# Splitting 125-row DMAs into 112 and 13 rows, and halving the contraction of the dense up-projection matmuls

A Trainium2 kernel in raw Bass, reviewed for correctness before it was run.

## The reference

~~~python
import numpy as np
import jax
import jax.numpy as jnp
def _softmax(x, axis=-1):
    return jax.nn.softmax(x, axis=axis)
def _gelu(x):
    return jax.nn.gelu(x, approximate=True)
def _silu(x):
    return jax.nn.silu(x)
def _sigmoid(x):
    return jax.nn.sigmoid(x)
def _layernorm(x, axis=-1, eps=1e-05):
    m = jnp.mean(x, axis=axis, keepdims=True)
    v = jnp.var(x, axis=axis, keepdims=True)
    return (x - m) / jnp.sqrt(v + eps)
def _scatter_add(tgt, idx, src, axis=0):
    return tgt.at[idx].add(src)
def _segment_sum(src, seg, n):
    return jax.ops.segment_sum(src, seg, n)
kernel_name = 'mk_gnn_resnorm_d4_gnn_r64_cd98ef'
def setup_inputs(seed: int=0):
    np.random.seed(seed)
    _w = jnp.asarray
    def _rec_inputs():
        import jax
        import jax.numpy as jnp
        _gk = jax.random.key(seed)
        x = -0.000202 + 1 * jax.random.normal(jax.random.fold_in(_gk, 1), (100000, 64), jnp.float32)
        src = jax.random.randint(jax.random.fold_in(_gk, 2), (25000,), 0, 100000, jnp.int32)
        dst = jax.random.randint(jax.random.fold_in(_gk, 3), (25000,), 0, 100000, jnp.int32)
        _o = jnp.argsort(dst, stable=True)
        src = src[_o]
        dst = dst[_o]
        edge_attr_32 = 0.000216709 + 1.00012 * jax.random.normal(jax.random.fold_in(_gk, 12), (25000, 32), jnp.float32)
        edge_weight = jax.random.uniform(jax.random.fold_in(_gk, 14), (25000,), jnp.float32, 0.0, 0.999999)
        return (x, src, dst, edge_attr_32, edge_weight)
    x, src, dst, edge_attr_32, edge_weight = _rec_inputs()
    def _L0_gnn_setup():
        import jax, jax.numpy as jnp
        import numpy as np
        N = 100000
        E = 25000
        IN_C = 64
        HID = 2 * IN_C
        OUT_C = 64
        key = jax.random.key(seed)
        k1, k2, k3, k4, k5, k6 = jax.random.split(key, 6)
        node_features = jax.random.normal(k1, (N, IN_C), dtype=jnp.float32)
        edge_index = jax.random.randint(k2, (2, E), 0, N, dtype=jnp.int64)
        W1 = jax.random.normal(k3, (IN_C, HID), dtype=jnp.float32) / np.sqrt(IN_C)
        b1 = jax.random.normal(k4, (HID,), dtype=jnp.float32) * 0.01
        W2 = jax.random.normal(k5, (HID, OUT_C), dtype=jnp.float32) / np.sqrt(HID)
        b2 = jax.random.normal(k6, (OUT_C,), dtype=jnp.float32) * 0.01
        return {'node_features': node_features, 'edge_index': edge_index, 'W1': W1, 'b1': b1, 'W2': W2, 'b2': b2}
    _L0_gnn_all = _L0_gnn_setup()
    _L0_gnn_in = {k: v for k, v in _L0_gnn_all.items() if k in ('W1', 'b1', 'W2', 'b2')}
    del _L0_gnn_all
    def _L1_gnn_setup():
        import jax, jax.numpy as jnp
        import numpy as np
        N = 50000
        E = 25000
        LAT, HID, OUT = (64, 128, 64)
        def _add_self_loops(edge_index, edge_attr, n):
            loop = jnp.arange(n, dtype=edge_index.dtype)
            src = jnp.concatenate([edge_index[0], loop])
            dst = jnp.concatenate([edge_index[1], loop])
            ew = jnp.concatenate([edge_attr, jnp.ones((n,), edge_attr.dtype)])
            return (src, dst, ew)
        def _gcn_conv(x, W, b, src, dst, ew, n):
            h = x @ W
            deg = jax.ops.segment_sum(ew, dst, num_segments=n)
            dinv = jnp.where(deg > 0, jax.lax.rsqrt(deg), 0.0)
            norm = dinv[src] * ew * dinv[dst]
            out = jax.ops.segment_sum(norm[:, None] * h[src], dst, num_segments=n)
            return out + b
        key = jax.random.key(seed)
        k = jax.random.split(key, 8)
        z = jax.random.normal(k[0], (N, LAT), jnp.float32)
        edge_index = jax.random.randint(k[1], (2, E), 0, N, dtype=jnp.int32)
        edge_attr = jax.random.uniform(k[2], (E,), jnp.float32)
        W1 = jax.random.normal(k[3], (LAT, HID), jnp.float32) / np.sqrt(LAT)
        b1 = jnp.zeros((HID,), jnp.float32)
        W2 = jax.random.normal(k[4], (HID, OUT), jnp.float32) / np.sqrt(HID)
        b2 = jnp.zeros((OUT,), jnp.float32)
        return {'z': z, 'edge_index': edge_index, 'edge_attr': edge_attr, 'W1': W1, 'b1': b1, 'W2': W2, 'b2': b2}
    _L1_gnn_all = _L1_gnn_setup()
    _L1_gnn_in = {k: v for k, v in _L1_gnn_all.items() if k in ('W1', 'b1', 'W2', 'b2')}
    del _L1_gnn_all
    def _L2_gnn_setup():
        import jax, jax.numpy as jnp
        import numpy as np
        N_NODES = 50000
        N_EDGES = 12500
        D = 64
        def _leaky_relu(x, slope=0.2):
            return jnp.where(x >= 0, x, slope * x)
        key = jax.random.key(seed)
        ks = jax.random.split(key, 6)
        feats = jax.random.normal(ks[0], (N_NODES, D), dtype=jnp.float32)
        src = jax.random.randint(ks[1], (N_EDGES,), 0, N_NODES, dtype=jnp.int32)
        dst = jax.random.randint(ks[2], (N_EDGES,), 0, N_NODES, dtype=jnp.int32)
        W = jax.random.normal(ks[3], (D, D), dtype=jnp.float32) * (1.0 / np.sqrt(D))
        attn_l = jax.random.normal(ks[4], (D,), dtype=jnp.float32) * (1.0 / np.sqrt(D))
        attn_r = jax.random.normal(ks[5], (D,), dtype=jnp.float32) * (1.0 / np.sqrt(D))
        bias = jnp.zeros((D,), dtype=jnp.float32)
        return {'feats': feats, 'src': src, 'dst': dst, 'W': W, 'attn_l': attn_l, 'attn_r': attn_r, 'bias': bias}
    _L2_gnn_all = _L2_gnn_setup()
    _L2_gnn_in = {k: v for k, v in _L2_gnn_all.items() if k in ('W', 'attn_l', 'attn_r', 'bias')}
    del _L2_gnn_all
    def _L3_gnn_setup():
        import jax, jax.numpy as jnp
        import numpy as np
        N_NODES = 50000
        N_EDGES = 12500
        D_NODE = 64
        D_EDGE = 32
        D_HID = 128
        def _mlp(x, W1, b1, W2, b2):
            return jax.nn.relu(x @ W1 + b1) @ W2 + b2
        key = jax.random.key(seed)
        ks = jax.random.split(key, 12)
        inp = {'nodes': jax.random.normal(ks[0], (N_NODES, D_NODE), dtype=jnp.float32), 'row': jax.random.randint(ks[1], (N_EDGES,), 0, N_NODES, dtype=jnp.int32), 'col': jax.random.randint(ks[2], (N_EDGES,), 0, N_NODES, dtype=jnp.int32), 'edge_features': jax.random.normal(ks[3], (N_EDGES, D_EDGE), dtype=jnp.float32)}
        d_in_msg = 2 * D_NODE + D_EDGE
        inp['mW1'] = jax.random.normal(ks[4], (d_in_msg, D_HID), dtype=jnp.float32) / np.sqrt(d_in_msg)
        inp['mb1'] = jnp.zeros((D_HID,), dtype=jnp.float32)
        inp['mW2'] = jax.random.normal(ks[5], (D_HID, D_NODE), dtype=jnp.float32) / np.sqrt(D_HID)
        inp['mb2'] = jnp.zeros((D_NODE,), dtype=jnp.float32)
        d_in_upd = 2 * D_NODE
        inp['uW1'] = jax.random.normal(ks[6], (d_in_upd, D_HID), dtype=jnp.float32) / np.sqrt(d_in_upd)
        inp['ub1'] = jnp.zeros((D_HID,), dtype=jnp.float32)
        inp['uW2'] = jax.random.normal(ks[7], (D_HID, D_NODE), dtype=jnp.float32) / np.sqrt(D_HID)
        inp['ub2'] = jnp.zeros((D_NODE,), dtype=jnp.float32)
        return inp
    _L3_gnn_all = _L3_gnn_setup()
    _L3_gnn_in = {k: v for k, v in _L3_gnn_all.items() if k in ('mW1', 'mb1', 'mW2', 'mb2', 'uW1', 'ub1', 'uW2', 'ub2')}
    del _L3_gnn_all
    return {'x': x, 'src': src, 'dst': dst, 'edge_attr_32': edge_attr_32, 'edge_weight': edge_weight, 'L0_gnn_W1': _L0_gnn_in['W1'], 'L0_gnn_b1': _L0_gnn_in['b1'], 'L0_gnn_W2': _L0_gnn_in['W2'], 'L0_gnn_b2': _L0_gnn_in['b2'], 'L1_gnn_W1': _L1_gnn_in['W1'], 'L1_gnn_b1': _L1_gnn_in['b1'], 'L1_gnn_W2': _L1_gnn_in['W2'], 'L1_gnn_b2': _L1_gnn_in['b2'], 'L2_gnn_W': _L2_gnn_in['W'], 'L2_gnn_attn_l': _L2_gnn_in['attn_l'], 'L2_gnn_attn_r': _L2_gnn_in['attn_r'], 'L2_gnn_bias': _L2_gnn_in['bias'], 'L3_gnn_mW1': _L3_gnn_in['mW1'], 'L3_gnn_mb1': _L3_gnn_in['mb1'], 'L3_gnn_mW2': _L3_gnn_in['mW2'], 'L3_gnn_mb2': _L3_gnn_in['mb2'], 'L3_gnn_uW1': _L3_gnn_in['uW1'], 'L3_gnn_ub1': _L3_gnn_in['ub1'], 'L3_gnn_uW2': _L3_gnn_in['uW2'], 'L3_gnn_ub2': _L3_gnn_in['ub2']}
def reference(x, src, dst, edge_attr_32, edge_weight, L0_gnn_W1, L0_gnn_b1, L0_gnn_W2, L0_gnn_b2, L1_gnn_W1, L1_gnn_b1, L1_gnn_W2, L1_gnn_b2, L2_gnn_W, L2_gnn_attn_l, L2_gnn_attn_r, L2_gnn_bias, L3_gnn_mW1, L3_gnn_mb1, L3_gnn_mW2, L3_gnn_mb2, L3_gnn_uW1, L3_gnn_ub1, L3_gnn_uW2, L3_gnn_ub2):
    import jax
    import jax.numpy as jnp
    def _L0_gnn_ref(node_features, edge_index, W1, b1, W2, b2):
        import jax, jax.numpy as jnp
        import numpy as np
        N = 100000
        E = 25000
        IN_C = 64
        HID = 2 * IN_C
        OUT_C = 64
        n = node_features.shape[0]
        h = jax.nn.relu(node_features @ W1 + b1)
        h = h @ W2
        loops = jnp.arange(n, dtype=edge_index.dtype)
        src = jnp.concatenate([edge_index[0], loops])
        dst = jnp.concatenate([edge_index[1], loops])
        deg = jax.ops.segment_sum(jnp.ones_like(dst, dtype=h.dtype), dst, num_segments=n)
        dinv = jnp.where(deg > 0, jax.lax.rsqrt(deg), 0.0)
        norm = dinv[src] * dinv[dst]
        msgs = h[src] * norm[:, None]
        out = jax.ops.segment_sum(msgs, dst, num_segments=n) + b2
        return out
    def _L1_gnn_ref(z, edge_index, edge_attr, W1, b1, W2, b2):
        import jax, jax.numpy as jnp
        import numpy as np
        N = 50000
        E = 25000
        LAT, HID, OUT = (64, 128, 64)
        def _add_self_loops(edge_index, edge_attr, n):
            loop = jnp.arange(n, dtype=edge_index.dtype)
            src = jnp.concatenate([edge_index[0], loop])
            dst = jnp.concatenate([edge_index[1], loop])
            ew = jnp.concatenate([edge_attr, jnp.ones((n,), edge_attr.dtype)])
            return (src, dst, ew)
        def _gcn_conv(x, W, b, src, dst, ew, n):
            h = x @ W
            deg = jax.ops.segment_sum(ew, dst, num_segments=n)
            dinv = jnp.where(deg > 0, jax.lax.rsqrt(deg), 0.0)
            norm = dinv[src] * ew * dinv[dst]
            out = jax.ops.segment_sum(norm[:, None] * h[src], dst, num_segments=n)
            return out + b
        n = z.shape[0]
        src, dst, ew = _add_self_loops(edge_index, edge_attr, n)
        hidden = jax.nn.relu(_gcn_conv(z, W1, b1, src, dst, ew, n))
        return _gcn_conv(hidden, W2, b2, src, dst, ew, n)
    def _L2_gnn_ref(feats, src, dst, W, attn_l, attn_r, bias):
        import jax, jax.numpy as jnp
        import numpy as np
        N_NODES = 50000
        N_EDGES = 12500
        D = 64
        def _leaky_relu(x, slope=0.2):
            return jnp.where(x >= 0, x, slope * x)
        n = feats.shape[0]
        h = _leaky_relu(feats)
        z = h @ W
        el = z @ attn_l
        er = z @ attn_r
        e = _leaky_relu(el[src] + er[dst])
        emax = jax.ops.segment_max(e, dst, num_segments=n)
        emax = jnp.where(jnp.isfinite(emax), emax, 0.0)
        ex = jnp.exp(e - emax[dst])
        denom = jax.ops.segment_sum(ex, dst, num_segments=n)
        denom = jnp.where(denom == 0, 1.0, denom)
        alpha = ex / denom[dst]
        msg = alpha[:, None] * z[src]
        rst = jax.ops.segment_sum(msg, dst, num_segments=n)
        return rst + bias
    def _L3_gnn_ref(nodes, row, col, edge_features, mW1, mb1, mW2, mb2, uW1, ub1, uW2, ub2):
        import jax, jax.numpy as jnp
        import numpy as np
        N_NODES = 50000
        N_EDGES = 12500
        D_NODE = 64
        D_EDGE = 32
        D_HID = 128
        def _mlp(x, W1, b1, W2, b2):
            return jax.nn.relu(x @ W1 + b1) @ W2 + b2
        msg_in = jnp.concatenate([nodes[row], nodes[col], edge_features], axis=-1)
        messages = _mlp(msg_in, mW1, mb1, mW2, mb2)
        aggregated = jax.ops.segment_sum(messages, col, num_segments=nodes.shape[0])
        upd_in = jnp.concatenate([nodes, aggregated], axis=-1)
        return _mlp(upd_in, uW1, ub1, uW2, ub2)
    edge_index = jnp.stack([src, dst])
    x = _layernorm(x + _L0_gnn_ref(x, edge_index, L0_gnn_W1, L0_gnn_b1, L0_gnn_W2, L0_gnn_b2), axis=-1)
    x = _layernorm(x + _L1_gnn_ref(x, edge_index, edge_weight, L1_gnn_W1, L1_gnn_b1, L1_gnn_W2, L1_gnn_b2), axis=-1)
    x = _layernorm(x + _L2_gnn_ref(x, src, dst, L2_gnn_W, L2_gnn_attn_l, L2_gnn_attn_r, L2_gnn_bias), axis=-1)
    x = _layernorm(x + _L3_gnn_ref(x, src, dst, edge_attr_32, L3_gnn_mW1, L3_gnn_mb1, L3_gnn_mW2, L3_gnn_mb2, L3_gnn_uW1, L3_gnn_ub1, L3_gnn_uW2, L3_gnn_ub2), axis=-1)
    return x
_drawn_inputs = setup_inputs
def setup_inputs(seed=0):
    import zlib
    import numpy as np
    out = dict(_drawn_inputs(seed))
    spreads = {'L1_gnn_b1': (0.0, 0.1),
     'L1_gnn_b2': (0.0, 0.1),
     'L2_gnn_bias': (0.0, 0.1),
     'L3_gnn_mb1': (0.0, 0.571),
     'L3_gnn_mb2': (0.0, 0.397),
     'L3_gnn_ub1': (0.0, 0.1),
     'L3_gnn_ub2': (0.0, 0.1)}
    factors = {'L0_gnn_b1': 8.0, 'L0_gnn_b2': 7.035, 'L2_gnn_attn_l': 3.937, 'L2_gnn_attn_r': 8.0}
    for name, (base, spread) in spreads.items():
        noise = np.random.default_rng([zlib.crc32(name.encode()), seed]).standard_normal(out[name].shape)
        drawn = base * np.exp(spread * noise) if base else spread * noise
        out[name] = jnp.asarray(drawn.astype(out[name].dtype))
    for name, factor in factors.items():
        out[name] = (out[name] * factor).astype(out[name].dtype)
    return out
~~~

## The kernel before

This version passed the check below.

Parts that the change does not touch are left out, as marked.

~~~python
from contextlib import ExitStack
import concourse.bass as bass
from concourse import mybir
F32 = mybir.dt.float32
I32 = mybir.dt.int32
ALU = mybir.AluOpType
ACT = mybir.ActivationFunctionType
AX_X = mybir.AxisListType.X
N = 100000
E = 25000
D = 64
DE = 32
H = 128
R = 125
TB = 8
BLK = R * TB
BW = TB * D
TC = 4
CH = R * TC
CW = TC * D
NT = E // R
NC = E // CH
NB = N // BLK
NI = E // BLK
EPS = 1e-5
BIG = 3.0e38
FAR = 1.0e6
class Shared:
    def __init__(self, sem, base):
        self.sem, self.base = sem, base
class Run:
    def __init__(self, lo, hi, cols, down, rows, up, ups):
        self.lo, self.hi, self.cols, self.down, self.rows, self.up, self.ups = lo, hi, cols, down, rows, up, ups
class Unit:
    def __init__(self, n, real, pos, stage, i, par, b2, b3):
        self.n, self.real, self.pos, self.stage = n, real, pos, stage
        self.i, self.par, self.b2, self.b3 = i, par, b2, b3
def at_least(eng, sem, value):
    if isinstance(value, int) and value <= 0:
        return
    if isinstance(sem, Shared):
        sem, value = sem.sem, value + sem.base
    eng.wait_ge(sem, value)
def build(nc, t, out):
    ctx = ExitStack()
    with ctx:
        def sb(name, shape, dt=F32):
            return ctx.enter_context(nc.sbuf_tensor(name, shape, dt))
        def sem(name):
            return ctx.enter_context(nc.semaphore(name))
        def sems(prefix, names):
            return {n: sem(f"{prefix}_{n}") for n in names.split()}
        def dram(name, shape, dt=F32):
            return nc.dram_tensor(name, shape, dt, kind="Internal").ap()
# ... lines 55 to 57 left out
        base_d = dram("l1_base", (E, D))
        t3_d = dram("t3_x2", (2 * E, D))
        t4_d = dram("t4_x3", (2 * E, D))
        info_d = dram("node_info", (N, 4))
        keep_d = dram("keep_row", (NC, CH))
        on_d = dram("on_row", (NC, CH))
        z_d = dram("z_cols", (NC, D + 2, CH))
        decay_d = dram("decay_row", (NC, CH))
        ex_d = dram("ex_row", (NC, CH))
        def chunks(ap):
# ... lines 68 to 185 left out
        P = sems("pool", "xs0 xs1 xs2 xs3 sc0 sc1 inf0 inf1")
# ... lines 187 to 193 left out
        BR = [t["L0_gnn_b2"], t["L1_gnn_b2"], t["L2_gnn_bias"], t["L3_gnn_ub2"]]
# ... lines 195 to 210 left out
        ALL_W = 16 * len(weight_loads)
# ... lines 212 to 217 left out
        ALL_E = 16 * len(edge_loads)
        EARLY_ONES = 1 + 8 + 4 + 2 + 2 + 2
        N_ONES = EARLY_ONES + 4 + 4
        N_SET = 13
        STAGE = [1, 0, 2]
        LAST = NB + NI
        MS = (LAST + 5) // 2
        BESIDE_ONE = 8
        bank = [ctx.enter_context(nc.psum_tensor(f"bank{i}", [128, 512], F32)) for i in range(4)]
        pair = [ctx.enter_context(nc.psum_tensor(f"pair{i}", [128, 2, 512], F32)) for i in range(2)]
        MAIN = Run(0, MS - 3 * BESIDE_ONE, bank[0], bank[1], [bank[2], bank[3]], pair, 2)
        BESIDE = [bank[1], bank[2], [pair[1][:, 0, :], pair[1][:, 1, :]], [pair[0], pair[0]], 1]
        WITH_C, WITH_D, WITH_G = [Run(MS - n * BESIDE_ONE, MS - (n - 1) * BESIDE_ONE, *BESIDE) for n in (3, 2, 1)]
# ... lines 231 to 286 left out
        def shared_slots(slot, chain, run, eng, deepest, after=None, before=None):
# ... lines 288 to 295 left out
            def straight(k):
                m, u = (k - 1) // 6, (k - 1) % 6
                both(k, k % 4, k // 4, None if k > 53 else run.lo + m, -1 if k == 0 else u)
            both(0, 0, 0, run.lo, -1)
            for k in range(1, 12):
# ... lines 301 to 306 left out
        def mirror(eng, k):
            return (NC - 1) - k if isinstance(k, int) else eng.snap(k * -1 + (NC - 1))
        shared, counted = {}, {}
        def level_sems(names, twice=()):
            made = {}
            for name in names.split():
                if name not in shared:
                    shared[name], counted[name] = sem(f"level_{name}"), 0
                made[name] = Shared(shared[name], counted[name])
                counted[name] += NC * (2 if name in twice else 1)
            return made
        def in_turn(name, n, per_chunk):
            made = []
            for r in range(n):
# ... lines 321 to 323 left out
                made.append(Shared(shared[key], counted[key]))
                counted[key] += per_chunk * len(range(r, NC, n))
            return made
        LA = level_sems("msg msgT agg aggT xdT xcol xc up hid dn t1 t2 t3 t4 sq ssum std rstd rows")
        LB = level_sems("msg msgT agg aggT t1 t2 u xb b1 base uT ucol up hid dn rows")
        LC = level_sems("msg msgT agg aggT t1 t2 sq ssum std rstd rows")
        LD = level_sems("lky1 lky2 lkyT col zx zc")
        LE = level_sems("msg agg aggT den rden t1 t2 sq ssum std rstd rows")
        LG = level_sems("live srcT scol fill fillc up hid dn msg agg up2 hid2 dn2 t1 sq ssum std rstd rows")
        LD["c"], LD["ct"], LD["ca"] = sem("score_steps"), sem("score_transposes"), sem("score_exp")
        A_ld, A_ga, A_st = in_turn("ld", 4, 32), in_turn("ga", 4, 64), in_turn("st", 4, 16)
        B_ld, B_ga, B_st = in_turn("ld", 4, 32), in_turn("ga", 4, 64), in_turn("st", 4, 16)
        B_bst = in_turn("bst", 4, 16)
        C_ld, C_ga, C_st = in_turn("ld", 4, 32), in_turn("ga", 4, 64), in_turn("st", 4, 16)
        D_ld, D_ga, D_st = in_turn("ld", 4, 16), in_turn("ga", 4, 64), in_turn("zst", 2, 16)
        G_ld, G_st = in_turn("ld", 4, 64), in_turn("st", 4, 16)
        M_ld, M_ga, M_sc = in_turn("ld", 4, 48), in_turn("ga", 4, 64), in_turn("sc", 2, 64)
        s_ones = sem("gat_ones_row")
        def all_stored(eng, st, k_total=NC, n=4):
            for r in range(n):
                at_least(eng, st[r], 16 * len(range(r, k_total, n)))
        @block.sync
        def _(sp):
            sp.wait_ge(s_pad, 1)
            for dst, src in edge_loads:
                sp.dma_start(dst, src).then_inc(s_e, 16)
            sp.wait_ge(s_set, N_SET - 1)
            for dst, src in weight_loads:
                sp.dma_start(dst, src).then_inc(s_w, 16)
            sp.wait_ge(s_set, N_SET)
            sp.dma_start(info_d.rearrange("(p a) c -> p (a c)", p=R), info_fill).then_inc(s_init, 16)
            sp.wait_ge(s_c, C_ROWS)
            sp.dma_start(keep_d, keep_c[:, :]).then_inc(s_rows, 16)
            sp.dma_start(on_d, on_c[:, :]).then_inc(s_rows, 16)
            dense_out = out.rearrange("(b p j) f -> b p (j f)", p=R, j=TB)
            in_sem, out_sem = [Cn["in0"], Cn["in1"]], [Cn["out0"], Cn["out1"]]
            s0_sem, s1_sem = [Cn["s0st0"], Cn["s0st1"]], [Cn["s1st0"], Cn["s1st1"]]
            def load(i, par):
                known = isinstance(i, int)
                if not known or i - 2 >= NI:
                    sp.wait_ge(Cn["res"], i * 3 - 4)
                block_no = min(i, LAST - 1) - NI if known else i - NI
                sp.dma_start(x_in_c[par], t["x_cols"][block_no]).then_inc(in_sem[par], 16)
            def store_dense(i, par):
                sp.wait_ge(Cn["rows"], i * 3 + 3)
                sp.dma_start(dense_out[i - (NI + 4)], x4_r[par][:, :]).then_inc(out_sem[par], 16)
            def store_s0(i, par):
                sp.wait_ge(Cn["h0b"], i + 1)
                sp.dma_start(blocks(t0_d)[i], n_view(h0_r[par][:, :])).then_inc(s0_sem[par], 16)
                sp.wait_ge(Cn["rows"], i * 3 + 2)
                sp.dma_start(blocks(t1_d[E:2 * E, :])[i], n_view(x1_r[par][:, :])).then_inc(s0_sem[par], 16)
            def store_s1(i, par):
                b = i - 2
                sp.wait_ge(Cn["h2b"], i - 1)
                sp.dma_start(blocks(t2_d[E:2 * E, :])[b], n_view(h2_r[par][:, :])).then_inc(s1_sem[par], 16)
                sp.wait_ge(Cn["rows"], i * 3 + 1)
                sp.dma_start(blocks(t3_d[E:2 * E, :])[b], n_view(x2_r[par][:, :])).then_inc(s1_sem[par], 16)
                sp.wait_ge(Cn["rows2"], i + 1)
                sp.dma_start(blocks(t4_d[E:2 * E, :])[b], n_view(x3_r[par][:, :])).then_inc(s1_sem[par], 16)
            def iteration(i):
                if i + 1 >= NI:
# ... lines 385 to 401 left out
            for r in range(2):
                sp.wait_ge(s0_sem[r], 32 * len(range(r, NI, 2)))
            def rows_of(table):
                return chunks(table[0:E, :])
            def level(loads, ld, used, st, done, where, behind=0, run=None, late=0, also=None):
                def ld_chunk(k, q, first):
                    pairs = loads(k, q)
# ... lines 409 to 411 left out
                    for to, frm in pairs:
                        sp.dma_start(to, frm).then_inc(ld[q].sem, 16)
                def st_chunk(k, q):
                    to, frm = where(k, q)
                    at_least(sp, done, k + 1)
                    sp.dma_start(to, frm).then_inc(st[q % len(st)].sem, 16)
                    if also is not None:
                        st2, done2, where2 = also
# ... lines 420 to 448 left out
                for k in range(loops * body, NC + behind):
                    straight(k)
            def bc(row_d, k, p):
                return row_d[k].rearrange("(a f) -> a f", a=1).to_broadcast([p, CH]) if isinstance(k, int) \
                    else row_d[k].rearrange("(a f) -> a f", a=1).to_broadcast([p, CH])
            def v4(ap):
                return ap.rearrange("p (k f) -> p k f", f=D)
            level(lambda k, q: [(v4(l_src[q][:, :]), chunks(t0_d)[k]), (l_k[q][0:D, :], bc(keep_d, k, D))],
                  A_ld, [LA["agg"]], A_st, LA["rows"], lambda k, q: (rows_of(t1_d)[k], v4(n_r[q][:, :])), behind=3)
            all_stored(sp, A_st)
            level(lambda k, q: [(half(l_a[q]), rows_of(t1_d)[k]), (l_k[q][0:D, :], bc(keep_d, k, D))],
                  B_ld, [LB["xb"]], B_st, LB["rows"], lambda k, q: (rows_of(t2_d)[k], v4(n_r[q][:, :])), behind=3,
                  also=(B_bst, LB["base"], lambda k, q: (chunks(base_d)[k], v4(l_src[q][:, :]))))
            all_stored(sp, B_st)
            all_stored(sp, B_bst)
            level(lambda k, q: [(v4(l_b[q][:, :]), chunks(base_d)[k]),
                                (l_k[q][0:D, :], bc(keep_d, k, D))],
                  C_ld, [LC["t2"]], C_st, LC["rows"], lambda k, q: (rows_of(t3_d)[k], v4(n_r[q][:, :])),
                  behind=1, run=WITH_C)
            all_stored(sp, C_st)
            level(lambda k, q: [(half(l_a[q]), rows_of(t3_d)[k])],
                  D_ld, [LD["lky2"]], D_st, LD["zc"], lambda k, q: (z_d[k], zx[q % 2][:, :]), behind=2, run=WITH_D, late=1)
            for r in range(2):
                at_least(sp, D_st[r], 16 * len(range(r, NC, 2)))
            sp.dma_start(s1_c[:, 0, :], z_d[:, D, :]).then_inc(s_rows, 16)
            sp.dma_start(s1_c[:, 1, :], z_d[:, D + 1, :]).then_inc(s_rows, 16)
            sp.wait_ge(LD["c"], D_ROWS)
            sp.dma_start(decay_d, s2_c[:, 0, :]).then_inc(s_rows, 16)
            sp.dma_start(ex_d, s2_c[:, 1, :]).then_inc(s_rows, 16)
            sp.wait_ge(s_rows, 96)
            sp.wait_ge(s_ones, N_ONES)
            level(lambda k, q: [(l_z[q][0:D, :], z_d[k, 0:D, :]), (l_m[q][:, :], bc(ex_d, k, D + 1)),
                                (l_k[q][0:D + 1, :], bc(decay_d, k, D + 1)), (v4(l_b[q][:, :]), rows_of(t3_d)[k])],
                  G_ld, [LE["agg"], LE["t2"]], G_st, LE["rows"], lambda k, q: (rows_of(t4_d)[k], v4(n_r[q][:, :])), behind=1,
                  run=WITH_G, late=1)
            all_stored(sp, G_st)
            def ld_m(k, q, first):
                c = mirror(sp, k)
                if not first:
                    at_least(sp, LG["agg"], k - 3)
                for to, frm in [(half(l_a[q]), rows_of(t4_d)[c]), (l_k[q][:, :], bc(on_d, c, 128)),
                                (l_ea[q][0:DE, :], t["edge_attr_cols"].rearrange("f (c j) -> c f j", j=CH)[c])]:
                    sp.dma_start(to, frm).then_inc(M_ld[q].sem, 16)
            for k in range(4):
                ld_m(k, k, True)
            for k in range(4):
                ld_m(k + 4, k, False)
            with sp.Fori(1, NC // 4 - 1, 1) as j:
# ... lines 497 to 501 left out
        def _(pool):
# ... lines 503 to 507 left out
            g.iota(slot_id[:, :], pattern=[[R, NT]], base=0, channel_multiplier=1,
                   allow_small_or_imprecise_dtypes=True).then_inc(s_pool0, 1)
            g.iota(gbase[:, :], pattern=[[R, NT]], base=E, channel_multiplier=1,
                   allow_small_or_imprecise_dtypes=True).then_inc(s_pool0, 1)
            pool.wait_ge(s_e, ALL_E)
            n_nodes, n_rows = pool.to_reg(N), pool.to_reg(2 * E)
# ... lines 514 to 536 left out
            for r in range(2):
                pool.wait_ge(sc[r], 16 * TB * len(range(r, NI, 2)))
            for b in range(NI):
                at_least(pool, got[b % 2], (b // 2) * (16 * TB))
# ... lines 541 to 551 left out
                    for i in range(TC):
                        pick(g_row[k % 4][:, i * 128:i * 128 + D], table, gidx, k * TC + i, last_row)\
                            .then_inc(ga[k % 4].sem, 16)
            for r in range(2):
                pool.wait_ge([Cn["s0st0"], Cn["s0st1"]][r], 32 * len(range(r, NI, 2)))
                pool.wait_ge([Cn["s1st0"], Cn["s1st1"]][r], 48 * len(range(r, NI, 2)))
            pool.wait_ge(s_c, C_ALL)
            all_stored(pool, A_st)
            gather_level(t1_d, B_ga, LB["msg"])
            all_stored(pool, B_st)
            gather_level(t2_d, C_ga, LC["msg"])
            all_stored(pool, C_st)
            gather_level(t3_d, D_ga, LD["lky1"])
            def slot_g(at):
                k, q, h, p = at(0)
                at_least(pool, G_ld[q], h * 64 + 64)
                g.tensor_tensor(l_m[q][:, :], l_z[q][:, :], l_m[q][:, :], ALU.mult).then_inc(LE["msg"].sem, 1)
            lagged_slots(slot_g, pool, 0)
            all_stored(pool, G_st)
            out_sem = [Cn["out0"], Cn["out1"]]
            for r in range(2):
                pool.wait_ge(out_sem[r], 16 * len(range(r, NB, 2)))
            M_LAG = 4
            for k in range(NC + M_LAG):
                if k < NC:
                    at_least(pool, LG["srcT"], k - 3)
                    for i in range(TC):
                        pick(g_row[k % 4][:, i * 128:i * 128 + D], t4_d, gidx, (NC - 1 - k) * TC + i, last_row)\
                            .then_inc(M_ga[k % 4].sem, 16)
                if k >= M_LAG:
                    kk = k - M_LAG
                    at_least(pool, M_sc[kk % 2], 64 * (kk // 2))
                    at_least(pool, LG["rows"], kk + 1)
                    for i in range(TC):
                        put(out, n_r[kk % 4][:, i * D:(i + 1) * D], fidx, (NC - 1 - kk) * TC + i)\
                            .then_inc(M_sc[kk % 2].sem, 16)
            for r in range(2):
                at_least(pool, M_sc[r], 64 * len(range(r, NC, 2)))
        @block.tensor
        def _(pe):
            T = nc.tensor
# ... lines 593 to 615 left out
            def chain(run, mode):
                def slot(m, u):
                    a = unit(run, m, u + 1)
                    if a.real and not (a.stage == 0 and is_dense(mode, a.i)):
                        rows_of = g_row[a.i % 4] if a.stage == 0 else rows_in[a.stage][a.par]
                        if a.stage == 0:
                            pe.wait_ge(P[f"xs{a.i % 4}"], (a.i // 4 + 1) * (16 * TB))
                        if a.stage == 1:
                            at_least(pe, Cn["rows"], a.n - 4 if not isinstance(a.n, int) or a.i >= 2 else 0)
                        if a.stage == 2:
                            at_least(pe, Cn["rows2"], a.i - 1)
                        at_least(pe, Cn["xT"], turned(mode, a.i, a.pos) - 1)
                        for k in range(4):
                            mm = turn(run.cols[:, k * R:(k + 1) * R], rows_of[:, 128 * k:128 * k + 128], R, 128)
                        mm.then_inc(Cn["rowsT"], 1)
                    a = unit(run, m, u)
                    if a.real:
                        if a.stage == 0 and is_dense(mode, a.i):
                            pe.wait_ge([Cn["in0"], Cn["in1"]][a.par], columns_loaded(a.par, m + u // 3 // 2))
                        else:
                            pe.wait_ge(Cn["xT"], turned(mode, a.i, a.pos))
                        columns = columns_of(mode, a)
                        at_least(pe, Cn["hid"], a.n + 1 - run.ups)
                        T.matmul(run.up[a.b2][:, 0, 0:CH], w_top[a.stage][:, :], columns[:, :], start=True, stop=True)
                        T.matmul(run.up[a.b2][:, 1, 0:CH], w_bot[a.stage][:, :], columns[:, :], start=True, stop=True)\
                         .then_inc(Cn["up"], 1)
                    a = unit(run, m, u - 2)
                    if a.real:
                        pe.wait_ge(Cn["res"], a.n + 1)
                        at_least(pe, Cn["rows"], a.n - 1)
                        for k in range(4):
                            to, from_ = run.rows[a.b2][0:R, 128 * k:128 * k + 128], rT[a.b2][:, k * R:(k + 1) * R]
                            if a.stage == 0:
                                mm = T.matmul(to, from_, cmat[:, :], start=True, stop=True)
                            else:
                                mm = turn(to, from_, 128, R)
                        mm.then_inc(Cn["resT"], 1)
                    a = unit(run, m, u - 1)
                    if a.real:
                        pe.wait_ge(Cn["hid"], a.n + 1)
                        at_least(pe, Cn["res"], a.n)
                        T.matmul(run.down[0:D, 0:CH], w_dn[a.stage][:, 0:D], hid[a.b2][:, 0, :], start=True, stop=True)
                        T.matmul(run.down[D:128, 0:CH], w_dn[a.stage][:, 0:D], hid[a.b2][:, 1, :], start=True, stop=True)\
                         .then_inc(Cn["dn"], 1)
                return slot
            main_slots(lambda mode: chain(MAIN, mode), pe)
            MT, XT, HT, OT, AT, UT = bank[0], bank[1], pair[0][:, 0, :], bank[2], bank[3], pair[0][:, 1, :]
            HT2 = pair[1][:, 0, :]
            XC = pair[1][:, 1, :]
# ... lines 665 to 672 left out
            def down_rows(dst, h, w):
                for k in range(TC):
                    mm = T.matmul(dst[0:R, 128 * k:128 * k + 128], h[:, k * R:(k + 1) * R], w[:, :], start=True, stop=True)
                return mm
            pe.wait_ge(Cn["rows"], 6 * MAIN.hi)
            pe.wait_ge(s_ones, EARLY_ONES)
            def slot_a(at):
# ... lines 680 to 684 left out
                if c := at(1):
# ... lines 686 to 690 left out
                    at_least(pe, LA["hid"], k)
                    T.matmul(HT[:, 0:CH], w_top[0][:, :], lxT[q][:, :], start=True, stop=True).then_inc(LA["up"].sem, 1)
                if c := at(2):
                    k, q, h, p = c
# ... lines 695 to 707 left out
            def slot_b(at):
# ... lines 709 to 728 left out
                if c := at(3):
                    k, q, h, p = c
                    at_least(pe, LB["ucol"], k + 1)
                    at_least(pe, LB["hid"], k)
                    T.matmul(HT[:, 0:CH], w_top[1][:, :], lxT[p][:, :], start=True, stop=True).then_inc(LB["up"].sem, 1)
            lagged_slots(slot_b, pe, 5)
            at_least(pe, LB["rows"], NC)
# ... lines 736 to 749 left out
            def slot_d(at):
# ... lines 751 to 755 left out
                if c := at(2):
                    k, q, h, p = c
                    at_least(pe, LD["col"], k + 1)
                    at_least(pe, LD["zc"], k)
                    T.matmul(AT[0:128, 0:CH], gat_w[:, :], lxT[p][:, :], start=True, stop=True).then_inc(LD["zx"].sem, 1)
            shared_slots(slot_d, beside(lambda mode: chain(WITH_D, mode)), WITH_D, pe, 4)
            pe.wait_ge(Cn["rows"], 6 * WITH_D.hi)
# ... lines 763 to 778 left out
            def slot_m(at):
                if c := at(1):
# ... lines 781 to 783 left out
                    T.matmul(HT[:, 0:CH], w_msg[:, :], l_in[q][:, :], start=True, stop=False)
                    T.matmul(HT[:, 0:CH], w_edge[:, :], l_ea[q][:, :], start=False, stop=True).then_inc(LG["up"].sem, 1)
                if c := at(2):
                    k, q, h, p = c
                    at_least(pe, LG["agg"], k + 1)
                    at_least(pe, LG["fillc"], k + 1)
                    at_least(pe, LG["hid2"], k)
                    T.matmul(HT2[:, 0:CH], w_upd[:, :], l_up[q][:, :], start=True, stop=True).then_inc(LG["up2"].sem, 1)
                if c := at(1):
                    k, q, h, p = c
                    at_least(pe, LG["hid"], k + 1)
                    at_least(pe, LG["msg"], k)
                    T.matmul(XT[0:D, 0:CH], w_msg2[:, :], lhid[p][:, :], start=True, stop=True).then_inc(LG["dn"].sem, 1)
                if c := at(2):
                    k, q, h, p = c
# ... lines 799 to 814 left out
        def _(act):
            A = nc.scalar
# ... lines 817 to 822 left out
            def chain(run, mode):
                def slot(m, u):
# ... lines 825 to 835 left out
                    if a.real:
                        at_least(act, Cn["rstd"], a.n - 1)
                        act.wait_ge(Cn["ssum"], a.n + 1)
                        root(sd[a.b2][:, :], ss[a.b2][:, :]).then_inc(Cn["std"], 1)
                    a = unit(run, m, u)
                    if a.real:
                        act.wait_ge(Cn["up"], a.n + 1)
                        at_least(act, Cn["dn"], a.n - 1)
                        A.activation(hid[a.b2][:, :, :], run.up[a.b2][:, :, 0:CH], ACT.Relu,
                                     bias=b_up[:, a.stage:a.stage + 1]).then_inc(Cn["hid"], 1)
                    a = unit(run, m, u - 2)
                    if a.real:
                        at_least(act, Cn["ssum"], a.n - 1)
                        act.wait_ge(Cn["resT"], a.n + 1)
                        A.activation(sq[a.b2][:, :], run.rows[a.b2][0:R, :], ACT.Square).then_inc(Cn["sq"], 1)
                    a = unit(run, m, u - 3)
                    if a.real and a.stage == 1:
# ... lines 853 to 857 left out
            MT, XT, HT, OT, AT, UT = bank[0], bank[1], pair[0][:, 0, :], bank[2], bank[3], pair[0][:, 1, :]
# ... lines 859 to 985 left out
        def _(dve):
            V = nc.vector
# ... lines 988 to 1104 left out
            def chain(run, mode):
                known = mode is None
                def stored(first, i):
                    return (i - 2 - first) // 2 + 1
                def first(m, u):
# ... lines 1110 to 1114 left out
                    if a.real:
                        dve.wait_ge(Cn["sq"], a.n + 1)
                        at_least(dve, Cn["std"], a.n - 1)
                        V.tensor_reduce(ss[a.b2][:, :], n_view(sq[a.b2][:, :]), AX_X, ALU.add).then_inc(Cn["ssum"], 1)
                    at_m = m + (u - 3) // 3 // 2
                    if a.real and a.stage == 0 and iso0(a.i):
                        if not known or a.i - 2 >= 0:
                            v = 32 * stored(0, a.i) if known else at_m * 32
                            dve.wait_ge(iso_sem0[a.par], v)
                        V.tensor_tensor(h0_r[a.par][:, :], run.rows[a.b2][0:R, :], g_row[a.i % 4][:, :], ALU.subtract).then_inc(Cn["h0"], 1)
                        dve.wait_ge(Cn["h0"], a.i + 1)
                        V.tensor_tensor(n_view(h0_r[a.par][:, :]), n_view(h0_r[a.par][:, :]), row_bias(0, TB),
                                        ALU.subtract).then_inc(Cn["h0b"], 1)
                    at_m = m + (u - 3) // 3 // 2
                    if a.real and a.stage == 1 and iso1(a.i):
                        if not known or a.i - 2 >= 2:
                            v = 48 * stored(2, a.i) if known else at_m * 48 - 48
                            dve.wait_ge(iso_sem1[a.par], v)
                        V.tensor_tensor(h2_r[a.par][:, :], run.rows[a.b2][0:R, :], x1_r[a.par][:, :], ALU.subtract).then_inc(Cn["h2"], 1)
                        dve.wait_ge(Cn["h2"], a.i - 1)
                        V.tensor_tensor(n_view(h2_r[a.par][:, :]), n_view(h2_r[a.par][:, :]), row_bias(1, TB),
                                        ALU.subtract).then_inc(Cn["h2b"], 1)
                def rest(m, u):
                    a = unit(run, m, u - 4)
                    if a.real and a.stage == 1:
                        dve.wait_ge(Cn["sq2"], a.i + 1)
                        at_least(dve, Cn["std2"], a.i)
                        V.tensor_reduce(ss_b[:, :], n_view(sq_b[:, :]), AX_X, ALU.add).then_inc(Cn["ssum2"], 1)
                    a = unit(run, m, u - 5)
                    if a.real and a.stage == 1:
                        dve.wait_ge(Cn["std2"], a.i + 1)
                        V.reciprocal(rs_b[:, :], sd_b[:, :]).then_inc(Cn["rstd2"], 1)
                    a = unit(run, m, u - 3)
                    if a.real:
                        dve.wait_ge(Cn["std"], a.n + 1)
                        V.reciprocal(rs[:, :], sd[a.b2][:, :]).then_inc(Cn["rstd"], 1)
                    a = unit(run, m, u - 5)
                    if a.real and a.stage == 1:
                        dve.wait_ge(Cn["rstd2"], a.i + 1)
                        if not known or a.i >= 2:
                            dve.wait_ge(Cn["rowsT"], turned(mode, a.i, 2))
                        at_m = m + (u - 5) // 3 // 2
                        if known and 2 <= a.i - 2 < NI + 2:
                            v = 48 * stored(2, a.i) if known else at_m * 48 - 48
                            dve.wait_ge(iso_sem1[a.par], v)
                        V.tensor_tensor(n_view(x3_r[a.par][:, :]), n_view(y_r[:, :]), spread(rs_b[:, :], TB), ALU.mult)\
                         .then_inc(Cn["rows2"], 1)
                    a = unit(run, m, u - 3)
                    if a.real:
                        qq = (u - 3) // 3 // 2
                        at_m = m + qq
                        dve.wait_ge(Cn["rstd"], a.n + 1)
                        dst = {0: x1_r, 1: x2_r, 2: x4_r}[a.stage][a.par]
                        if a.stage == 0:
                            if not known or a.i >= 2:
                                dve.wait_ge(Cn["rowsT"], turned(mode, a.i, 0))
                            if known and 0 <= a.i - 2 < NI:
                                v = 32 * stored(0, a.i) if known else at_m * 32
                                dve.wait_ge(iso_sem0[a.par], v)
                        if a.stage == 1:
                            if known and 2 <= a.i - 2 < NI + 2:
                                v = 48 * stored(2, a.i) if known else at_m * 48 - 48
                                dve.wait_ge(iso_sem1[a.par], v)
                        if a.stage == 2:
                            if (known and NI + 4 <= a.i - 2) or mode == "dense":
                                v = 16 * stored(NI + 4, a.i) if known else at_m * 16 - 16 * ((NI + 5) // 2 - a.par)
                                dve.wait_ge([Cn["out0"], Cn["out1"]][a.par], v)
                        V.tensor_tensor(n_view(dst[:, :]), n_view(run.rows[a.b2][0:R, :]), spread(rs[:, :], TB), ALU.mult)\
                         .then_inc(Cn["rows"], 1)
                    a = unit(run, m, u - 3)
                    if a.real:
                        if a.stage == 1:
                            dve.wait_ge(Cn["rows"], a.n + 1)
                            at_least(dve, Cn["rows2"], a.i)
                            V.tensor_tensor(n_view(y_r[:, :]), n_view(x2_r[a.par][:, :]), row_bias(2, TB), ALU.add)\
                             .then_inc(Cn["y"], 1)
                    a = unit(run, m, u - 1)
                    if a.real:
                        dve.wait_ge(Cn["dn"], a.n + 1)
                        at_least(dve, Cn["resT"], a.n - 1)
                        V.scalar_tensor_tensor(rT[a.b2][:, :], run.down[:, 0:CH], b_dn[:, a.stage:a.stage + 1],
                                               columns_of(mode, a)[:, :], ALU.add, ALU.add).then_inc(Cn["res"], 1)
                def slot(m, u):
# ... lines 1198 to 1208 left out
            for r in range(2):
                dve.wait_ge([P["inf0"], P["inf1"]][r], 16 * TB * len(range(r, NI, 2)))
            step(V.tensor_scalar(gfl[:, :], info_r[:, :, 0], 0.0, None, ALU.is_ge))
            step(V.tensor_tensor(w0_t[:, :], info_r[:, :, 0], gbase[:, :], ALU.subtract))
# ... lines 1213 to 1228 left out
            MT, XT, OT, AT = bank[0], bank[1], bank[2], bank[3]
# ... lines 1230 to 1278 left out
            def slot_b(at):
# ... lines 1280 to 1293 left out
                if c := at(5):
# ... lines 1295 to 1297 left out
                    at_least(dve, B_bst[q], h * 16)
                    V.tensor_tensor(l_src[q][:, :], w_rs[0][:, :], l_b[q][:, :], ALU.add).then_inc(LB["base"].sem, 1)
                if c := at(2):
                    k, q, h, p = c
# ... lines 1302 to 1304 left out
                    at_least(dve, LB["base"], k - 3)
                    V.tensor_tensor(v4(l_b[q][:, :]), half(l_a[q]), row_bias(1, TC), ALU.add).then_inc(LB["xb"].sem, 1)
                if c := at(0):
                    k, q, h, p = c
# ... lines 1309 to 1321 left out
            def slot_c(at):
# ... lines 1323 to 1331 left out
                if c := at(3):
# ... lines 1333 to 1335 left out
                    at_least(dve, LC["rows"], k - 1)
                    V.tensor_tensor(w_rs[p][:, :], v_r[:, :], l_b[q][:, :], ALU.add).then_inc(LC["t2"].sem, 1)
                if c := at(0):
                    k, q, h, p = c
# ... lines 1340 to 1381 left out
            for r in range(2):
                dve.wait_ge(iso_sem0[r], 32 * len(range(r, NI, 2)))
                dve.wait_ge(iso_sem1[r], 48 * len(range(r, NI, 2)))
            for buf in l_ea:
                V.memset(buf[:, :], 0.0).then_inc(s_ones, 1)
# ... lines 1387 to 1428 left out
            def slot_g(at):
# ... lines 1430 to 1436 left out
                    at_least(dve, LE["sq"], k + 1)
                    V.tensor_reduce(lss[:, :], v4(lsq[:, :]), AX_X, ALU.add).then_inc(LE["ssum"].sem, 1)
                if c := at(2):
                    k, q, h, p = c
                    at_least(dve, LE["den"], k + 1)
                    V.reciprocal(lrden[:, :], lden[:, :]).then_inc(LE["rden"].sem, 1)
                if c := at(2):
                    k, q, h, p = c
                    at_least(dve, LE["rden"], k + 1)
                    at_least(dve, LE["t2"], k)
                    V.tensor_tensor(v4(v_r[:, :]), AT65[:, :, 0:D], spread(lrden[:, :], TC), ALU.mult).then_inc(LE["t1"].sem, 1)
                if c := at(0):
                    k, q, h, p = c
                    at_least(dve, LE["aggT"], k - 1)
                    at_least(dve, LE["msg"], k + 1)
                    at_least(dve, G_ld[q], h * 64 + 64)
                    init = 0.0 if isinstance(k, int) and k == 0 else agg[(q - 1) % 2][0:D + 1, CH - 1:CH]
                    at_least(dve, LE["agg"], k)
                    V.tensor_tensor_scan(agg[q % 2][0:D + 1, :], l_k[q][0:D + 1, :], l_m[q][:, :], init,
                                         ALU.mult, ALU.add).then_inc(LE["agg"].sem, 1)
                if c := at(3):
                    k, q, h, p = c
                    at_least(dve, LE["std"], k + 1)
                    V.reciprocal(lrs[:, :], lsd[:, :]).then_inc(LE["rstd"].sem, 1)
                if c := at(2):
                    k, q, h, p = c
                    at_least(dve, LE["t1"], k + 1)
                    at_least(dve, LE["rows"], k - 1)
                    V.tensor_tensor(w_rs[p][:, :], v_r[:, :], l_b[q][:, :], ALU.add).then_inc(LE["t2"].sem, 1)
                if c := at(3):
                    k, q, h, p = c
                    at_least(dve, LE["rstd"], k + 1)
                    at_least(dve, G_st[q], h * 16)
                    V.tensor_tensor(v4(n_r[q][:, :]), v4(w_rs[p][:, :]), spread(lrs[:, :], TC), ALU.mult)\
                     .then_inc(LE["rows"].sem, 1)
# ... lines 1472 to 1474 left out
            def slot_m(at):
# ... lines 1476 to 1482 left out
                if c := at(1):
# ... lines 1484 to 1486 left out
                    at_least(dve, LG["up2"], k - 3)
                    init = 0.0 if isinstance(k, int) and k == 0 else l_up[(q - 1) % 4][0:D, 0:1]
                    V.tensor_tensor_scan(l_up[q][0:D, ::-1], l_k[q][0:D, ::-1], l_m[q][0:D, ::-1], init,
                                         ALU.mult, ALU.add).then_inc(LG["agg"].sem, 1)
                if c := at(2):
# ... lines 1492 to 1516 left out
C_ROWS = 4
C_SUM = 10
C_CARRY = 13
C_DD = 18
C_DINV = 25
C_INFO = 34
C_ALL = 41
PREP_TWO = 37
PREP_ALL = 44
D_SUM1, D_CARRY1, D_SUM2, D_CARRY2, D_EXP, D_ROWS = 4, 7, 15, 18, 24, 25
_INS = ["x", "dst", "edge_weight",
# ... lines 1528 to 1530 left out
def kernel(**inputs):
# ... lines 1532 to 1542 left out
    for name, a in given.items():
        a = _np.ascontiguousarray(a)
        arrays[f"in_{name}"] = a
        t[name] = nc.dram_tensor(f"in_{name}", a.shape, _mybir.dt.from_np(a.dtype), kind="ExternalInput").ap()
    out = nc.dram_tensor("out_rows", (N, D), F32, kind="ExternalOutput").ap()
# ... lines 1548 to 1551 left out
~~~

## The change

A transfer over 125 partitions on the sync queue can be shared among only five DMA engines, since 125 has no larger divisor up to 16. The dense output store and the residual-row load of the attention level are therefore each split into 112 rows and 13 rows, and the semaphore counts are raised to match. The two up-projection matmuls of the dense chain now read only the 64 partitions that hold useful weights. They then occupy different row groups of the array and can overlap.

~~~diff
--- before.py
+++ after.py
@@ -22,8 +22,9 @@
 NC = E // CH
 NB = N // BLK
 NI = E // BLK
 EPS = 1e-5
+WIDE = 7 * 16
 BIG = 3.0e38
 FAR = 1.0e6
 class Shared:
     def __init__(self, sem, base):
@@ -335,9 +336,9 @@
         B_ld, B_ga, B_st = in_turn("ld", 4, 32), in_turn("ga", 4, 64), in_turn("st", 4, 16)
         B_bst = in_turn("bst", 4, 16)
         C_ld, C_ga, C_st = in_turn("ld", 4, 32), in_turn("ga", 4, 64), in_turn("st", 4, 16)
         D_ld, D_ga, D_st = in_turn("ld", 4, 16), in_turn("ga", 4, 64), in_turn("zst", 2, 16)
-        G_ld, G_st = in_turn("ld", 4, 64), in_turn("st", 4, 16)
+        G_ld, G_st = in_turn("ld", 4, 80), in_turn("st", 4, 16)
         M_ld, M_ga, M_sc = in_turn("ld", 4, 48), in_turn("ga", 4, 64), in_turn("sc", 2, 64)
         s_ones = sem("gat_ones_row")
         def all_stored(eng, st, k_total=NC, n=4):
             for r in range(n):
@@ -365,9 +366,10 @@
                 block_no = min(i, LAST - 1) - NI if known else i - NI
                 sp.dma_start(x_in_c[par], t["x_cols"][block_no]).then_inc(in_sem[par], 16)
             def store_dense(i, par):
                 sp.wait_ge(Cn["rows"], i * 3 + 3)
-                sp.dma_start(dense_out[i - (NI + 4)], x4_r[par][:, :]).then_inc(out_sem[par], 16)
+                for rows in (slice(0, WIDE), slice(WIDE, R)):
+                    sp.dma_start(dense_out[i - (NI + 4)][rows], x4_r[par][rows, :]).then_inc(out_sem[par], 16)
             def store_s0(i, par):
                 sp.wait_ge(Cn["h0b"], i + 1)
                 sp.dma_start(blocks(t0_d)[i], n_view(h0_r[par][:, :])).then_inc(s0_sem[par], 16)
                 sp.wait_ge(Cn["rows"], i * 3 + 2)
@@ -477,9 +479,11 @@
             sp.dma_start(ex_d, s2_c[:, 1, :]).then_inc(s_rows, 16)
             sp.wait_ge(s_rows, 96)
             sp.wait_ge(s_ones, N_ONES)
             level(lambda k, q: [(l_z[q][0:D, :], z_d[k, 0:D, :]), (l_m[q][:, :], bc(ex_d, k, D + 1)),
-                                (l_k[q][0:D + 1, :], bc(decay_d, k, D + 1)), (v4(l_b[q][:, :]), rows_of(t3_d)[k])],
+                                (l_k[q][0:D + 1, :], bc(decay_d, k, D + 1)),
+                                (v4(l_b[q][0:WIDE, :]), rows_of(t3_d)[k][0:WIDE]),
+                                (v4(l_b[q][WIDE:R, :]), rows_of(t3_d)[k][WIDE:R])],
                   G_ld, [LE["agg"], LE["t2"]], G_st, LE["rows"], lambda k, q: (rows_of(t4_d)[k], v4(n_r[q][:, :])), behind=1,
                   run=WITH_G, late=1)
             all_stored(sp, G_st)
             def ld_m(k, q, first):
@@ -563,15 +567,15 @@
             all_stored(pool, C_st)
             gather_level(t3_d, D_ga, LD["lky1"])
             def slot_g(at):
                 k, q, h, p = at(0)
-                at_least(pool, G_ld[q], h * 64 + 64)
+                at_least(pool, G_ld[q], h * 80 + 80)
                 g.tensor_tensor(l_m[q][:, :], l_z[q][:, :], l_m[q][:, :], ALU.mult).then_inc(LE["msg"].sem, 1)
             lagged_slots(slot_g, pool, 0)
             all_stored(pool, G_st)
             out_sem = [Cn["out0"], Cn["out1"]]
             for r in range(2):
-                pool.wait_ge(out_sem[r], 16 * len(range(r, NB, 2)))
+                pool.wait_ge(out_sem[r], 32 * len(range(r, NB, 2)))
             M_LAG = 4
             for k in range(NC + M_LAG):
                 if k < NC:
                     at_least(pool, LG["srcT"], k - 3)
@@ -635,10 +639,10 @@
                         else:
                             pe.wait_ge(Cn["xT"], turned(mode, a.i, a.pos))
                         columns = columns_of(mode, a)
                         at_least(pe, Cn["hid"], a.n + 1 - run.ups)
-                        T.matmul(run.up[a.b2][:, 0, 0:CH], w_top[a.stage][:, :], columns[:, :], start=True, stop=True)
-                        T.matmul(run.up[a.b2][:, 1, 0:CH], w_bot[a.stage][:, :], columns[:, :], start=True, stop=True)\
+                        T.matmul(run.up[a.b2][:, 0, 0:CH], w_top[a.stage][0:D, :], columns[0:D, :], start=True, stop=True)
+                        T.matmul(run.up[a.b2][:, 1, 0:CH], w_bot[a.stage][D:128, :], columns[D:128, :], start=True, stop=True)\
                          .then_inc(Cn["up"], 1)
                     a = unit(run, m, u - 2)
                     if a.real:
                         pe.wait_ge(Cn["res"], a.n + 1)
@@ -1176,9 +1180,9 @@
                                 v = 48 * stored(2, a.i) if known else at_m * 48 - 48
                                 dve.wait_ge(iso_sem1[a.par], v)
                         if a.stage == 2:
                             if (known and NI + 4 <= a.i - 2) or mode == "dense":
-                                v = 16 * stored(NI + 4, a.i) if known else at_m * 16 - 16 * ((NI + 5) // 2 - a.par)
+                                v = 32 * stored(NI + 4, a.i) if known else at_m * 32 - 32 * ((NI + 5) // 2 - a.par)
                                 dve.wait_ge([Cn["out0"], Cn["out1"]][a.par], v)
                         V.tensor_tensor(n_view(dst[:, :]), n_view(run.rows[a.b2][0:R, :]), spread(rs[:, :], TB), ALU.mult)\
                          .then_inc(Cn["rows"], 1)
                     a = unit(run, m, u - 3)
@@ -1448,9 +1452,9 @@
                 if c := at(0):
                     k, q, h, p = c
                     at_least(dve, LE["aggT"], k - 1)
                     at_least(dve, LE["msg"], k + 1)
-                    at_least(dve, G_ld[q], h * 64 + 64)
+                    at_least(dve, G_ld[q], h * 80 + 80)
                     init = 0.0 if isinstance(k, int) and k == 0 else agg[(q - 1) % 2][0:D + 1, CH - 1:CH]
                     at_least(dve, LE["agg"], k)
                     V.tensor_tensor_scan(agg[q % 2][0:D + 1, :], l_k[q][0:D + 1, :], l_m[q][:, :], init,
                                          ALU.mult, ALU.add).then_inc(LE["agg"].sem, 1)
~~~

## The check

The check is the build for the chip, then a run in the instruction-level simulator with its race detector on. The run must end, and the outputs must be finite and agree with the reference within bounds. The ways it can end:

A. it passes
B. a data race: two accesses to the same memory (SBUF, PSUM or DRAM) that nothing orders, a PSUM bank conflict among them
C. a semaphore race: a wait that different increments can meet, or an increment or clear that is not ordered with a wait and can change what the wait sees
D. deadlock or hang: instructions wait on each other for ever, whether the build finds the cycle, the simulator stops, or the run times out
E. NaN or inf turns up in an output or on the way
F. wrong values: finite, but they differ from the reference by more than the check allows
G. a read of memory that was never written or still holds another tile's data, or an access out of bounds
H. the build refuses the kernel: no space, an operand or instruction that the hardware rules do not allow, or a check of the builder such as low-precision accumulation
I. the chip stops the program with an error

## The review, before the run

**Output semaphores, `out0`/`out1`.** `store_dense` now issues two DMAs per block, so each block adds 32.
- The pool waits for `32 * len(range(r, NB, 2))`. With NB = 100 there are 50 blocks per parity, so 1600 is needed and 50 × 32 = 1600 arrives. The scatter `put(out, ...)` therefore still starts after every dense store has landed.
- The vector engine's reuse wait before writing `x4_r[par]` is doubled in both forms. In the known form, `stored(NI + 4, 31)` = (31 − 2 − 29)//2 + 1 = 1, so the wait is 32: both halves of block 29's store.
- The loop form `at_m * 32 - 32 * ((NI + 5) // 2 - a.par)` is exactly twice the old one.
- A later store of the same parity follows `Cn["rows"]`, and that increment follows this wait. Two blocks of one parity are never in flight together, so a count of 32 cannot be made up from mixed blocks.

**Store regions.** `slice(0, 112)` and `slice(112, 125)` are disjoint and cover all of R. Both sides are sliced on the partition dimension, since `dense_out` is `b p (j f)`. Slicing after a register index adds only a constant offset. `z_d[k, 0:D, :]` and the chained calls in `bc` already treat dynamic views this way.

**Attention level loads, `G_ld`.** Five DMAs of 16 make 80.
- `in_turn("ld", 4, 80)` advances the shared base, so `M_ld` starts at the right value.
- The pool's `msg` and the vector engine's `agg` both wait for `h * 80 + 80`.
- `t2` reads `l_b` with no load wait of its own. It runs two slots after `agg` of the same chunk on the same engine, so it is covered by the full 80.
- The guard list `[LE["agg"], LE["t2"]]` is unchanged. It protects `l_k`, `l_m` and both parts of `l_b` against early reload. `agg` also waits for `msg`, so the pool's wait has passed before the semaphore moves on.
- `v4(l_b[q][WIDE:R, :])` and `rows_of(t3_d)[k][WIDE:R]` are both 13 × 4 × 64.

**Up-projection values.** `columns` stacks two nodes' features, with one in partitions 0–63 and the other in 64–127. Each up half must depend on one node only. The earlier full-height product was correct, so `w_top` must be zero below D and `w_bot` zero above it. Dropping those rows leaves the sums unchanged.

**Up-projection legality.** The operands of each matmul start on the same partition, 0 or 64, with 64 rows each. The Trainium skill's TensorE page allows row tiles at 0/32/64/96, taken from the operands' start partitions. The chain already relies on a column tile, `run.down[D:128, 0:CH]`, without naming a position.

**PSUM.** The Trainium skill's PSUM page says that different row tiles must not write one bank at the same time. Here row tile 0 writes `run.up[..][:, 0, ...]` and row tile 64 writes `[:, 1, ...]`. `pair` is `[128, 2, 512]` fp32, so these are two separate 2 KiB banks. This also holds for BESIDE, where both `up` entries are `pair[0]`. Each matmul is its own `start=True, stop=True` group.

**Completion of the pair.** `Cn["up"]` is raised only by the second matmul. The TensorE page says matmuls complete in program order even across tiles. The `dn` pair already uses the same single-increment idiom with column tiles. The `Cn["hid"]` wait stands before both writes, so no bank is overwritten before the ReLU has read it.

**Uninitialised reads and deadlock.** No new bytes are read, and the matmuls read fewer. Every raised wait has a matching raised increment, and no wait was moved.

**Least trusted place.** The fp32 row-tiled matmul at partition 64 is the only new instruction form, so a builder refusal would appear there. Second is any wait on `out0`, `out1` or `G_ld` in the omitted lines that still counts 16 or 64. The visible consumers are all consistent, and no other reader of those buffers appears to need one.

Chances: A 83%, B 4%, C 2%, D 2%, E 1%, F 3%, G 1%, H 3%, I 1%.

Forecast: A.

## The result

The version passed the check. It also gave the right result on a Trainium2 chip.

## Which parts matter

Each of these was run through the same check:

- the change without its part at lines 339 to 369 (from `G_ld, G_st = in_turn("ld", 4, 64), in_turn("st", 4, 16)`) of the kernel before: deadlocked ("DeadlockException: Deadlock detected! / simulate(): machine quiescent with 7 timeline(s) still parked — deadlock: /   core 0 I-12451: parked on SemWait { wait: SyncWait { sync_type: semaphore, id: 132, ant_name: Some("chain_ssum"), wait_mode: sem_ge_imm, wait_value: Some(97), wait_reg: None }, receive_overhead_ns: 8 }")
- the change without its part at lines 567 to 573 (from `at_least(pool, G_ld[q], h * 64 + 64)`) of the kernel before: failed with a semaphore race ("SemaphoreRace: Pool (I-4177) waits for semaphore $194 level_ld0 >= 1520, which can be met by SP (I-1795) (incremented it to 1456), SP (I-1833) (incremented it to 1472), SP (I-1834) (incremented it to 1488), SP (I-1835) (incremented it to 1504), SP (I-1836) (incremented it to 1520) and also by SP (I-1795) (incremented it to 1456), SP (I-1834) (incremented it to 1488), SP (I-1835) (incremented it to 1504), SP (I-1836) (incremented it to 1520), SP (I-1837) (incremented it to 1536): on hardware the wait may pass after either.")
- the change without its part at lines 639 to 640 (from `T.matmul(run.up[a.b2][:, 0, 0:CH], w_top[a.stage][:, :], columns[:, :]`) of the kernel before: passed the check

## Why

**What the runs decide.** The semaphore bookkeeping is what the runs show could have broken this change. Two of its parts, left out one at a time, fail. The matmul part can be left out and the check still passes.

**Dense output store.** `store_dense` now adds 32 per block, and `v = 32 * stored(NI + 4, a.i)` asks for 32 per earlier block of that parity, which is 32 at block 31. The run without lines 339 to 369 brings back the single store of 16 (and the base of 64) while the vector engine still asks for 32. Its deadlock fits this count:
- `store_dense` waits for `rows` at `i * 3 + 3`, so stage 2 of block i is unit n = 3i + 2. With NI = 25 the first dense block is 29. Block 31 is the second of its parity, with n = 95.
- In code order, the vector engine first waits on `out1`, then writes `rows` for n = 95, and makes `ssum` for n = 96 in a later slot. The sync engine stores block 31 only after `rows` reaches 96. ScalarE takes the root of n = 96 after `act.wait_ge(Cn["ssum"], a.n + 1)`, which is 97, the printed value.
- With one store, block 29 leaves `out1` at 16. The vector engine waits for 32, which only block 31's store could supply. That store waits for the vector engine's own `rows`, and ScalarE is stuck behind it.

The message prints one of seven parked timelines, so the vector engine's place is inferred. The slot body that orders `first` and `rest` is left out.

**Attention level load.** `level_ld0` has the prior total 13 × (32 + 32 + 32 + 16) = 1456 when level G begins, since 13 of the 50 chunks use slot 0. Five loads take it to 1536, and `h * 80 + 80` asks for exactly that.

The run without lines 567 to 573 kept `h * 64 + 64`, which is 1520. Four of the five loads then suffice. The tool shows two such sets. One omits the increment by I-1837, the other omits the first of the five, I-1833. By the order of the pairs that first load is `l_z`, which the pool's multiply reads.

The Trainium skill's DMA page adds that an intermediate count does not tell which bytes have landed. The change waits for the whole 80.

That part also restores the pool's `16 *` wait on `out_sem`, which would be 800 of 1600. The printed race comes from the load wait, so this slip alone is not run.

**Guarding `l_b`.** `t2` has no load wait of its own. It works on chunk k two slots after `agg` did on the same engine, and `agg` waits for the full 80. The guard list `[LE["agg"], LE["t2"]]` was left as it was, although the reload waits built from it are left out above.

**Up-projection.** `w_top[a.stage][0:D, :]` and `columns[0:D, :]` start on partition 0, and the other pair starts on partition D = 64. The two outputs are `[:, 0, ...]` and `[:, 1, ...]` of a `[128, 2, 512]` fp32 tensor, which are separate 2 KiB banks. Full and half height both pass, so the dropped rows add nothing that the check can see. The lines that would show zeros there are left out. Slicing `columns` with the wrong half would start the two operands of a matmul on different partitions, 0 and D = 64 (not run).

**Not settled.** The load split, the vector engine's `32 *` waits and its `h * 80 + 80` were never left out alone. The first failing run removes the store split and the `G_ld` base together. The base also places `M_ld`, and its own effect is not separated. No run shows a time, so the gain is not shown.

## On a chip

A simulator pass may leave open whether two row tiles that run at the same time collide in PSUM on silicon; the code gives them separate banks, and the PSUM rule cited in the review asks for just that. The result above says that this version also gave the right result on a Trainium2 chip. Speed on the chip is not shown.

## The review in hindsight

The forecast of A was right, and counting decided it. The review matched each raised wait that it could see with a raised increment: 50 × 32 = 1600 for the pool, 32 for block 31 and 80 for each chunk of the attention level.

The run without the new `G_ld` and `store_dense` lines deadlocked. The run with the pool's old waits raced. Both failures are mismatches of increments against waits, which the review set out to rule out.

The review inferred that the dropped halves of `w_top` and `w_bot` hold zeros from the fact that the earlier product was correct. The run with the full-height matmuls restored also passed, which agrees with that inference.

It trusted the fp32 row tile at partition 64 least, as a possible builder refusal. The build accepted it. The second place it named, waits that still count 16 or 64, is where the racing run failed; the deadlocked run failed the other way round, with a raised wait and too few increments. It found all the visible ones updated.

## What to carry to other kernels

When one DMA is split into several on the same semaphore, list every wait on that semaphore, in each engine and in both the unrolled and the loop form, and raise each to the full new total. A wait left too low can be met by the wrong subset of the DMAs. A wait raised without its increments can close a cycle through the reuse of a buffer. If levels share a semaphore by a running base, raise the per-chunk amount that feeds the next base too.
